# A change to a kernel

A Trainium2 kernel in Tile for eight cores. Each change is traced through the code before it is run; then its result is given, and at the end why.

## The reference

~~~python
import numpy as np
import jax
import jax.numpy as jnp
def _softmax(x, axis=-1):
    return jax.nn.softmax(x, axis=axis)
def _gelu(x):
    return jax.nn.gelu(x, approximate=True)
def _silu(x):
    return jax.nn.silu(x)
def _sigmoid(x):
    return jax.nn.sigmoid(x)
def _layernorm(x, axis=-1, eps=1e-05):
    m = jnp.mean(x, axis=axis, keepdims=True)
    v = jnp.var(x, axis=axis, keepdims=True)
    return (x - m) / jnp.sqrt(v + eps)
def _scatter_add(tgt, idx, src, axis=0):
    return tgt.at[idx].add(src)
def _segment_sum(src, seg, n):
    return jax.ops.segment_sum(src, seg, n)
kernel_name = 'mk_adj_ffn_d1_adj_r2_20ecc3'
def setup_float32(seed: int=0):
    np.random.seed(seed)
    _w = jnp.asarray
    def _rec_inputs():
        import jax
        import jax.numpy as jnp
        _gk = jax.random.key(0)
        x = -0.0005207 + 1.001 * jax.random.normal(jax.random.fold_in(_gk, 1), (128, 128, 128), jnp.float32)
        _w = (1.0 + jnp.arange(128, dtype=jnp.float32)) ** (-0.5)
        _w = _w / _w.mean()
        _pij = jnp.clip(0.03125 * _w[:, None] * _w[None, :], 0.0, 1.0)
        _a = jax.random.uniform(jax.random.fold_in(_gk, 2), (128, 128, 128)) < _pij
        _a = jnp.logical_or(_a, jnp.swapaxes(_a, -1, -2))
        _a = jnp.logical_or(_a, jnp.eye(128, dtype=bool))
        _af = _a.astype(jnp.float32)
        _af = _af * jax.random.uniform(jax.random.fold_in(_gk, 3), (128, 128, 128), jnp.float32, 0.05, 1)
        adj = _af
        return (x, adj)
    x, adj = _rec_inputs()
    def _L0_gnn_setup():
        import jax, jax.numpy as jnp
        import numpy as np
        EPS = 1e-07
        key = jax.random.key(0)
        k1, k2, k3, k4, k5 = jax.random.split(key, 5)
        B, L, D, U = (8, 512, 128, 128)
        seq_data = jax.random.normal(k1, (B, L, D), dtype=jnp.float32)
        graph = jax.random.uniform(k2, (B, L, L), dtype=jnp.float32)
        scale = 1.0 / np.sqrt(D)
        e_weight = jax.random.normal(k3, (D, U), dtype=jnp.float32) * scale
        Wx = jax.random.normal(k4, (U, U), dtype=jnp.float32) * scale
        Wh = jax.random.normal(k5, (U, U), dtype=jnp.float32) * scale
        b = jnp.zeros((U,), dtype=jnp.float32)
        return {'seq_data': seq_data, 'graph': graph, 'e_weight': e_weight, 'Wx': Wx, 'Wh': Wh, 'b': b}
    _L0_gnn_all = _L0_gnn_setup()
    _L0_gnn_in = {k: v for k, v in _L0_gnn_all.items() if k in ('e_weight', 'Wx', 'Wh', 'b')}
    del _L0_gnn_all
    def _L0_ffn_setup():
        import jax, jax.numpy as jnp
        import numpy as np
        B, S, H, F, E, K = (8, 2048, 128, 256, 16, 2)
        EPS = 1e-05
        key = jax.random.key(0)
        ks = jax.random.split(key, 9)
        sc = 0.02
        return {'x': jax.random.normal(ks[0], (B, S, H), dtype=jnp.float32), 'gate_w': jax.random.normal(ks[1], (H, E), dtype=jnp.float32) * sc, 'gate_b': jnp.zeros((E,), dtype=jnp.float32), 'w1': jax.random.normal(ks[2], (E, H, F), dtype=jnp.float32) * sc, 'b1': jnp.zeros((E, F), dtype=jnp.float32), 'w2': jax.random.normal(ks[3], (E, F, H), dtype=jnp.float32) * sc, 'b2': jnp.zeros((E, H), dtype=jnp.float32), 'gamma': jnp.ones((H,), dtype=jnp.float32), 'beta': jnp.zeros((H,), dtype=jnp.float32)}
    _L0_ffn_all = _L0_ffn_setup()
    _L0_ffn_in = {k: v for k, v in _L0_ffn_all.items() if k in ('gate_w', 'gate_b', 'w1', 'b1', 'w2', 'b2', 'gamma', 'beta')}
    del _L0_ffn_all
    return {'x': x, 'adj': adj, 'L0_gnn_e_weight': _L0_gnn_in['e_weight'], 'L0_gnn_Wx': _L0_gnn_in['Wx'], 'L0_gnn_Wh': _L0_gnn_in['Wh'], 'L0_gnn_b': _L0_gnn_in['b'], 'L0_ffn_gate_w': _L0_ffn_in['gate_w'], 'L0_ffn_gate_b': _L0_ffn_in['gate_b'], 'L0_ffn_w1': _L0_ffn_in['w1'], 'L0_ffn_b1': _L0_ffn_in['b1'], 'L0_ffn_w2': _L0_ffn_in['w2'], 'L0_ffn_b2': _L0_ffn_in['b2'], 'L0_ffn_gamma': _L0_ffn_in['gamma'], 'L0_ffn_beta': _L0_ffn_in['beta']}
def reference_float32(x, adj, L0_gnn_e_weight, L0_gnn_Wx, L0_gnn_Wh, L0_gnn_b, L0_ffn_gate_w, L0_ffn_gate_b, L0_ffn_w1, L0_ffn_b1, L0_ffn_w2, L0_ffn_b2, L0_ffn_gamma, L0_ffn_beta):
    import jax
    import jax.numpy as jnp
    def _L0_gnn_ref(seq_data, graph, e_weight, Wx, Wh, b):
        import jax, jax.numpy as jnp
        import numpy as np
        EPS = 1e-07
        beta = jnp.einsum('bld,du->blu', seq_data, e_weight)
        norm = jnp.maximum(jnp.sum(graph, axis=2), EPS)
        beta = beta / norm[:, :, None]
        agg = jnp.einsum('blu,blm->bmu', beta, graph)
        B, L, U = agg.shape
        h0 = jnp.zeros((B, U), dtype=agg.dtype)
        def step(h, x):
            h = jnp.tanh(x @ Wx + h @ Wh + b)
            return (h, h)
        _, ys = jax.lax.scan(step, h0, jnp.swapaxes(agg, 0, 1))
        return jnp.swapaxes(ys, 0, 1)
    def _L0_ffn_ref(x, gate_w, gate_b, w1, b1, w2, b2, gamma, beta):
        import jax, jax.numpy as jnp
        import numpy as np
        B, S, H, F, E, K = (8, 2048, 128, 256, 16, 2)
        EPS = 1e-05
        gate_logits = x @ gate_w + gate_b
        topk_vals, topk_idx = jax.lax.top_k(gate_logits, K)
        topk_w = jax.nn.softmax(topk_vals, axis=-1)
        h = jax.nn.relu(jnp.einsum('bsh,ehf->bsef', x, w1) + b1)
        expert_out = jnp.einsum('bsef,efh->bseh', h, w2) + b2
        sel = jnp.take_along_axis(expert_out, topk_idx[:, :, :, None], axis=2)
        moe = jnp.sum(topk_w[..., None] * sel, axis=2)
        y = x + moe
        mu = jnp.mean(y, axis=-1, keepdims=True)
        var = jnp.var(y, axis=-1, keepdims=True)
        return (y - mu) / jnp.sqrt(var + EPS) * gamma + beta
    x = x + _L0_gnn_ref(_layernorm(x, axis=-1), adj, L0_gnn_e_weight, L0_gnn_Wx, L0_gnn_Wh, L0_gnn_b)
    x = x + _L0_ffn_ref(_layernorm(x, axis=-1), L0_ffn_gate_w, L0_ffn_gate_b, L0_ffn_w1, L0_ffn_b1, L0_ffn_w2, L0_ffn_b2, L0_ffn_gamma, L0_ffn_beta)
    return x
_drawn_inputs = setup_float32
def setup_float32(seed=0):
    import zlib
    import numpy as np
    out = dict(_drawn_inputs(seed))
    spreads = {'L0_gnn_b': (0.0, 0.1),
     'L0_ffn_gate_b': (0.0, 0.1),
     'L0_ffn_b1': (0.0, 0.8),
     'L0_ffn_b2': (0.0, 0.267),
     'L0_ffn_gamma': (1.0, 0.2),
     'L0_ffn_beta': (0.0, 0.1)}
    factors = {'L0_ffn_w1': 3.836, 'L0_ffn_w2': 3.031}
    for name, (base, spread) in spreads.items():
        noise = np.random.default_rng([zlib.crc32(name.encode()), seed]).standard_normal(out[name].shape)
        drawn = base * np.exp(spread * noise) if base else spread * noise
        out[name] = jnp.asarray(drawn.astype(out[name].dtype))
    for name, factor in factors.items():
        out[name] = (out[name] * factor).astype(out[name].dtype)
    return out
def setup_inputs():
    return {k: jnp.asarray(v).astype(jnp.bfloat16) for k, v in setup_float32(0).items()}
def reference(**inputs):
    out = reference_float32(**{k: v.astype(jnp.float32) for k, v in inputs.items()})
    return jax.tree.map(lambda v: v.astype(jnp.bfloat16), out)
~~~

## The kernel

This version passes the check below.

~~~python
import contextlib
from concourse import mybir, masks
import concourse.bass as bass
BF = mybir.dt.bfloat16
F32 = mybir.dt.float32
ALU = mybir.AluOpType
ACTF = mybir.ActivationFunctionType
ENG = mybir.EngineType
NB = 16
L = 128
D = 128
NE = 16
S = 8
NCH = L // S
SP_ = 32
NA = 10
NXP = 5
NSEM = 16
def input_shard_spec():
    cores = ("core_a", "core_b", "hbm")
    return {"x": (cores, None, None), "adj": (cores, None, None)}
def kernel(tc, ins, outs):
    nc = tc.nc
    x, adj = ins["x"], ins["adj"]
    out = outs[0]
    st = contextlib.ExitStack()
    with st:
        st.enter_context(tc.manual_schedule())
        cst = st.enter_context(tc.tile_pool(name="cst", bufs=1))
        wk = st.enter_context(tc.tile_pool(name="wk", bufs=3))
        big = st.enter_context(tc.tile_pool(name="big", bufs=3))
        hp = st.enter_context(tc.tile_pool(name="hp", bufs=5))
        dr = st.enter_context(tc.tile_pool(name="dr", bufs=3, space=bass.MemoryType.DRAM))
        ppx = st.enter_context(tc.tile_pool(name="ppx", bufs=2, space=bass.MemoryType.PSUM))
        ppz = st.enter_context(tc.tile_pool(name="ppz", bufs=3, space=bass.MemoryType.PSUM))
        ppo = st.enter_context(tc.tile_pool(name="ppo", bufs=2, space=bass.MemoryType.PSUM))
        ppt = st.enter_context(tc.tile_pool(name="ppt", bufs=1, space=bass.MemoryType.PSUM))
        x_l = cst.tile([128, NB, D], BF, name="x_l")
        g_l = cst.tile([128, NB, L], BF, name="g_l")
        ew = cst.tile([128, 128], BF, name="ew")
        wx = cst.tile([128, 128], BF, name="wx")
        wh = cst.tile([128, 128], BF, name="wh")
        bvec = cst.tile([128, 1], BF, name="bvec")
        gw = cst.tile([128, NE], BF, name="gw")
        b2 = cst.tile([128, D], BF, name="b2")
        gam = cst.tile([128, D], BF, name="gam")
        bet = cst.tile([128, D], BF, name="bet")
        gbt = cst.tile([128, NE], BF, name="gbt")
        w1 = cst.tile([128, NE, 256], BF, name="w1")
        w1a = cst.tile([128, NE, 256], BF, name="w1a")
        x_t = cst.tile([128, NCH, D], BF, name="x_t")
        w2 = cst.tile([128, NE, 2, D], BF, name="w2")
        def ld_x(c):
            def f():
                nc.sync.dma_start(out=x_t[:, c, :], in_=x[:, c * S:(c + 1) * S, :].rearrange("b t d -> b (t d)"))
            return f
        for q in range(4):
            bs = slice(q * 4, q * 4 + 4)
            nc.sync.dma_start(out=x_l[:, bs, :], in_=x[bs].rearrange("b l d -> l b d"))
            nc.sync.dma_start(out=g_l[:, bs, :], in_=adj[bs].rearrange("b l d -> l b d"))
        nc.scalar.dma_start(out=ew[:], in_=ins["L0_gnn_e_weight"][:, :])
        nc.scalar.dma_start(out=wx[:], in_=ins["L0_gnn_Wx"][:, :])
        warm = cst.tile([128, 1], F32, name="warm")
        nc.vector.memset(warm[:], 0.0)
        nc.scalar.activation(warm[:], warm[:], ACTF.Tanh)
        nc.sync.dma_start(out=wh[:], in_=ins["L0_gnn_Wh"][:, :])
        nc.sync.dma_start(out=bvec[:], in_=ins["L0_gnn_b"][:].rearrange("(p o) -> p o", o=1))
        nc.sync.dma_start(out=w1[:], in_=ins["L0_ffn_w1"].rearrange("e h f -> h e f"))
        nc.sync.dma_start(out=gw[:], in_=ins["L0_ffn_gate_w"][:, :])
        for c in range(4):
            ld_x(c)()
        nc.sync.dma_start(out=w1a[127:128, :, :], in_=ins["L0_ffn_b1"].rearrange("(o e) f -> o e f", o=1))
        nc.sync.dma_start(out=gbt[:], in_=ins["L0_ffn_gate_b"][:].partition_broadcast(128))
        nc.sync.dma_start(out=bet[:], in_=ins["L0_ffn_beta"][:].partition_broadcast(128))
        nc.sync.dma_start(out=w2[:], in_=ins["L0_ffn_w2"].rearrange("e (a p) h -> p e a h", p=128))
        nc.vector.memset(b2[:], 0.0)
        nc.sync.dma_start(out=b2[0:NE, :], in_=ins["L0_ffn_b2"][:, :])
        nc.sync.dma_start(out=gam[:], in_=ins["L0_ffn_gamma"][:].partition_broadcast(128))
        for c in range(4, NCH):
            ld_x(c)()
        idf = cst.tile([128, 128], F32, name="idf")
        masks.make_identity(nc, idf[:])
        half = cst.tile([128, 4], F32, name="half")
        nc.gpsimd.memset(half[:], 0.5)
        nhalf = cst.tile([128, 1], F32, name="nhalf")
        nc.gpsimd.memset(nhalf[:], -0.5)
        h0 = cst.tile([128, NB], BF, name="h0")
        nc.vector.memset(h0[:], 0.0)
        ones = cst.tile([128, 512], BF, name="ones")
        nc.vector.memset(ones[:], 1.0)
        Gp = [cst.tile([128, 128], BF, name=f"Gp{i}") for i in range(2)]
        xa = [cst.tile([128, 128], BF, name=f"xa{i}") for i in range(2)]
        for i in range(2):
            nc.vector.memset(Gp[i][:], 0.0)
            nc.vector.memset(xa[i][:], 1.0)
        cmat = cst.tile([128, 128], BF, name="cmat")
        nc.vector.tensor_scalar(cmat[:], idf[:], 1.0 / 128, None, ALU.subtract)
        idb = cst.tile([128, 128], BF, name="idb")
        nc.vector.tensor_copy(idb[:], idf[:])
        amat = cst.tile([128, 128], BF, name="amat")
        nc.gpsimd.affine_select(out=amat[:], in_=idb[:], compare_op=ALU.is_ge, fill=-1.0, base=126,
                                pattern=[[0, 128]], channel_multiplier=-1)
        rmat = cst.tile([128, 128], BF, name="rmat")
        nc.vector.tensor_copy(rmat[:], idb[:])
        nc.vector.memset(rmat[:, 127:128], -1.0)
        nc.gpsimd.affine_select(out=rmat[:], in_=rmat[:], compare_op=ALU.is_ge, fill=0.0, base=126,
                                pattern=[[0, 128]], channel_multiplier=-1)
        bdiag = cst.tile([128, 128], BF, name="bdiag")
        igh = cst.tile([128, 128 + NE], BF, name="igh")
        nc.vector.tensor_copy(igh[:, 0:128], idf[:])
        gl = cst.tile([128, NE], BF, name="gl")
        W = cst.tile([128, 128], BF, name="W")
        xT = cst.tile([128, NCH, 128], BF, name="xT")
        P_sb = cst.tile([128, L, NB], BF, name="P_sb")
        def rsq(o, v):
            nc.gpsimd.tensor_scalar(o, v, 1e-5, None, ALU.add)
            nc.gpsimd.tensor_tensor(o, o, nhalf[:], ALU.pow)
        pst = {}
        def fuse_w():
            p_e = ppt.tile([128, 128], F32, name="pt", tag="pt")
            nc.tensor.matmul(p_e[:], lhsT=ew[:], rhs=cmat[:], start=True, stop=True)
            ewT = cst.tile([128, 128], BF, name="ewT")
            nc.scalar.copy(ewT[:], p_e[:])
            p_w = ppt.tile([128, 128], F32, name="pt", tag="pt")
            nc.tensor.matmul(p_w[:], lhsT=ewT[:], rhs=wx[:], start=True, stop=True)
            nc.scalar.copy(W[:], p_w[:])
        def prep_stats(q):
            mv = wk.tile([128, 4, 2], F32, name="mv", bufs=4)
            sums = wk.tile([128, 4], F32, name="sums", bufs=4)
            rs = wk.tile([128, 4], F32, name="rs", bufs=4)
            pst[q] = mv, sums, rs
            stt = wk.tile([128, 4, 6], F32, name="stt", bufs=4)
            for j in range(4):
                nc.vector.bn_stats(stt[:, j, :], x_l[:, q * 4 + j, :])
            for j in range(4):
                nc.vector.bn_aggr(mv[:, j, :], stt[:, j, :])
            nc.gpsimd.tensor_scalar(rs[:], mv[:, :, 1], 1e-5, None, ALU.add)
            nc.gpsimd.tensor_tensor(rs[:], rs[:], half[:], ALU.pow)
            for j in range(4):
                junk = wk.tile([128, L], BF, name="junk")
                nc.scalar.activation(junk[:], g_l[:, q * 4 + j, :], ACTF.Copy, accum_out=sums[:, j:j + 1])
        def prep_agg(q):
            bs = slice(q * 4, q * 4 + 4)
            mv, sums, rs = pst[q]
            ri = wk.tile([128, 4], F32, name="ri", bufs=4)
            nc.vector.scalar_tensor_tensor(ri[:], sums[:], 1e-7, rs[:], ALU.max, ALU.mult)
            rr = wk.tile([128, 4], F32, name="rr", bufs=4)
            nc.vector.reciprocal(rr[:], ri[:])
            pz = ppz.tile([128, 4, 128], F32, name="pz", tag="pz")
            xs = wk.tile([128, 4, D], BF, name="xs", bufs=4)
            nc.vector.tensor_tensor(xs[:], x_l[:, bs, :], rr[:].unsqueeze(2).to_broadcast([128, 4, D]), ALU.mult)
            for j in range(4):
                nc.tensor.matmul(pz[:, j, :], lhsT=xs[:, j, :], rhs=g_l[:, q * 4 + j, :], start=True, stop=True)
            if q < 3:
                nc.scalar.copy(P_sb[:, :, bs], pz[:].rearrange("p b m -> p m b"))
            else:
                nc.scalar.copy(P_sb[:, 0:SP_, bs], pz[:, :, 0:SP_].rearrange("p b m -> p m b"))
                nc.vector.tensor_copy(P_sb[:, SP_:, bs], pz[:, :, SP_:].rearrange("p b m -> p m b"))
        yT = {}
        psx = {}
        def scan_bias(k):
            def f():
                p = ppx.tile([128, SP_, NB], F32, name="px", tag="px")
                psx[k] = p
                nc.tensor.matmul(p[:], lhsT=bdiag[:], rhs=ones[:], start=True, stop=False, skip_group_check=True)
            return f
        def scan_pre(k, lo=0, hi=SP_):
            def f():
                nc.tensor.matmul(psx[k][:, lo:hi, :], lhsT=W[:], rhs=P_sb[:, k * SP_ + lo:k * SP_ + hi, :],
                                 start=False, stop=False, skip_group_check=True)
            return f
        prep_stats(0)
        prep_stats(1)
        fuse_w()
        prep_agg(0)
        prep_stats(2)
        prep_agg(1)
        prep_stats(3)
        nc.vector.tensor_scalar(bdiag[:], idf[:], bvec[:, 0:1], None, ALU.mult)
        scan_bias(0)()
        prep_agg(2)
        prep_agg(3)
        units = []
        def add(key, fn):
            units.append((key, len(units), fn))
        def aug_gate():
            p = ppt.tile([128, NE], F32, name="pt", tag="pt")
            nc.tensor.matmul(p[:], lhsT=cmat[:], rhs=gw[:], start=True, stop=True)
            nc.vector.tensor_copy(igh[:, 128:], p[:])
            nc.vector.tensor_tensor(gl[:], p[:], igh[:, 128:], ALU.subtract)
        augp = {}
        def aug_w1(e):
            def f():
                augp[e] = ppz.tile([128, 256], F32, name="pz", tag="pz")
                nc.tensor.matmul(augp[e][:], lhsT=amat[:], rhs=w1[:, e, :], start=True, stop=True)
            return f
        def aug_w1b(e):
            def f():
                nc.scalar.copy(w1a[0:127, e, :], augp[e][0:127, :])
            return f
        def tr_x(i):
            def f():
                p = ppz.tile([128, 4, 128], BF, name="pz", tag="pz")
                for j in range(4):
                    nc.tensor.transpose(p[:, j, :], x_t[:, 4 * i + j, :], idb[:])
                nc.vector.tensor_copy(xT[:, 4 * i:4 * i + 4, :], p[:])
            return f
        def scan_step(t):
            def f():
                c, tl = divmod(t, S)
                if tl == 0:
                    yT[c] = big.tile([128, NB, S], BF, name="yT", bufs=5)
                if t == 0:
                    hprev = h0[:]
                else:
                    pc, ptl = divmod(t - 1, S)
                    hprev = yT[pc][:, :, ptl]
                ps = psx[t // SP_][:, t % SP_, :]
                nc.tensor.matmul(ps, lhsT=wh[:], rhs=hprev, start=False, stop=True, skip_group_check=True)
            return f
        def scan_act(t):
            def f():
                c, tl = divmod(t, S)
                nc.scalar.activation(yT[c][:, :, tl], psx[t // SP_][:, t % SP_, :], ACTF.Tanh)
            return f
        TF = 5.0
        G8 = TF / 8
        ev = [dr.tile([8, 128, D], BF, name=f"ev{c}", bufs=1) for c in range(NCH)]
        osb = [cst.tile([128, D], BF, name=f"osb{c}") for c in range(NCH)]
        env = {c: {} for c in range(NCH)}
        cc = st.enter_context(tc.collective(replica_groups=[list(range(8))],
                                            shared_outs=[e[:] for e in ev], sems=NSEM))
        def stage_a(c, ab):
            e_ = env[c]
            def a0():
                p = ppt.tile([128, 128 + NE], F32, name="pt", tag="pt")
                yf = yT[c][:].rearrange("p b t -> p (b t)")
                pg = p[:, 128:]
                nc.tensor.matmul(p[:], lhsT=yf, rhs=igh[:], start=True, stop=False, skip_group_check=True)
                nc.tensor.matmul(pg, lhsT=yf, rhs=gl[:], start=False, stop=False, skip_group_check=True)
                nc.tensor.matmul(pg, lhsT=xT[:, c, :], rhs=igh[:, 128:], start=False, stop=False, skip_group_check=True)
                nc.tensor.matmul(pg, lhsT=xT[:, c, :], rhs=gl[:], start=False, stop=True, skip_group_check=True)
                e_["p"] = p
            def a1():
                x1 = e_["x1"] = wk.tile([128, D], F32, name="x1", bufs=3)
                nc.vector.tensor_tensor(x1[:], e_["p"][:, 0:128], x_t[:, c, :], ALU.add)
            def a1b():
                pg = e_["pg"] = wk.tile([128, NE], F32, name="pg")
                nc.scalar.copy(pg[:], e_["p"][:, 128:])
            def a2():
                stt = e_["st"] = wk.tile([128, 6], F32, name="st1")
                nc.vector.bn_stats(stt[:], e_["x1"][:])
            def a3():
                mv = e_["mv"] = wk.tile([128, 2], F32, name="mv1")
                nc.vector.bn_aggr(mv[:], e_["st"][:])
            def a4():
                r = e_["r"] = wk.tile([128, 1], F32, name="r1")
                rsq(r[:], e_["mv"][:, 1:2])
            def a4b():
                e_["x1b"] = wk.tile([128, D], F32, name="x1b", bufs=6)
                nc.gpsimd.tensor_tensor(e_["x1b"][:], e_["x1"][:], bet[:], ALU.add)
            def a5():
                lg = e_["lg"] = wk.tile([128, NE], F32, name="lg")
                nc.vector.scalar_tensor_tensor(lg[:], e_["pg"][:], e_["r"][:, 0:1], gbt[:], ALU.mult, ALU.add)
            def a6():
                mx = e_["mx"] = wk.tile([128, 8], F32, name="mx")
                nc.vector.max(mx[:], e_["lg"][:])
            def a7():
                nc.vector.tensor_scalar(xa[c % 2][:, 0:127], e_["x1"][:, 0:127], e_["mv"][:, 0:1], e_["r"][:, 0:1],
                                        ALU.subtract, ALU.mult)
            def a8():
                ctr = e_["ctr"] = wk.tile([128, 1], F32, name="ctr")
                mx = e_["mx"]
                nc.vector.tensor_scalar(ctr[:], mx[:, 0:1], mx[:, 1:2], -0.5, ALU.add, ALU.mult)
            def a9():
                msk = e_["msk"] = wk.tile([128, NE], F32, name="msk")
                nc.vector.tensor_scalar(msk[:], e_["lg"][:], e_["mx"][:, 1:2], 0.5, ALU.is_ge, ALU.mult)
            def a10():
                th = e_["th"] = wk.tile([128, NE], F32, name="th")
                nc.scalar.activation(th[:], e_["lg"][:], ACTF.Tanh, bias=e_["ctr"][:, 0:1])
            def a11():
                nc.vector.scalar_tensor_tensor(Gp[c % 2][:, 0:NE], e_["th"][:], 1.0, e_["msk"][:], ALU.add, ALU.mult)
            def a12():
                p2 = ppt.tile([128, 128], BF, name="pt", tag="pt")
                nc.tensor.transpose(p2[:], xa[c % 2][:], idb[:])
                e_["p2"] = p2
            def a13():
                e_["xaT"] = big.tile([128, 128], BF, name="xaT", bufs=5)
                nc.scalar.copy(e_["xaT"][:], e_["p2"][:])
            def a14():
                p = ppt.tile([128, 128], BF, name="pt", tag="pt")
                nc.tensor.transpose(p[:], Gp[c % 2][:], idb[:])
                e_["p3"] = p
            def a15():
                e_["GT"] = big.tile([128, 128], BF, name="GT", bufs=5)
                nc.vector.tensor_copy(e_["GT"][:], e_["p3"][:])
            def a16():
                wbc = e_["wbc"] = big.tile([128, NE, 128], BF, name="wbc", bufs=3)
                scr = dr.tile([NE, 128], BF, name="scr")
                nc.sync.dma_start(out=scr[:], in_=e_["GT"][0:NE, :])
                nc.sync.dma_start(out=wbc[:].rearrange("p e t -> p (e t)"),
                                  in_=scr[:].rearrange("e t -> (e t)").partition_broadcast(128))
            fast = ((0.05, a0), (0.4, a1), (0.38, a1b), (0.65, a2), (0.95, a3), (1.15, a4), (1.9, a4b), (2.1, a5),
                    (2.35, a6), (2.4, a7), (2.7, a8), (2.75, a9), (2.95, a10), (2.9, a12), (3.2, a13), (3.4, a11),
                    (3.6, a14), (3.8, a15), (4.1, a16))
            slots = ((0.7, a0), (2.0, a1), (1.15, a1b), (2.35, a2), (2.87, a3), (3.1, a4), (8.1, a4b), (4.4, a5),
                     (4.75, a6), (4.9, a7), (5.32, a8), (5.5, a9), (6.05, a10), (5.6, a12), (6.4, a13), (7.15, a11),
                     (7.6, a14), (8.05, a15), (8.4, a16))
            for (d, f), (ds, _) in zip(fast, slots):
                add(ab + d if c < 3 else ab + G8 * (ds - 0.3), f)
        def XS(c, i):
            def f():
                if i == 0:
                    env[c]["xs"] = big.tile([128, NA, 128], BF, name="xse", bufs=3)
                en, a, b = ((nc.gpsimd, 0, 2), (nc.gpsimd, 2, NXP), (nc.vector, NXP, NA))[i]
                en.tensor_tensor(env[c]["xs"][:, a:b, :], env[c]["wbc"][:, a:b, :],
                                 env[c]["xaT"][:].unsqueeze(1).to_broadcast([128, b - a, 128]), ALU.mult)
            return f
        ga = []
        for i in range(0, NA, 2):
            ga.append(("A", [(i, 0), (i, 1), (i + 1, 0), (i + 1, 1)]))
        d0 = NA
        gd = [("D", [(d0 + k, 0) for k in range(4)]), ("D", [(d0 + k, 1) for k in range(4)]),
              ("D", [(d0 + 4, 0), (d0 + 5, 0), (d0 + 4, 1), (d0 + 5, 1)])]
        groups = [gd[0], ga[0], gd[1], ga[1], ga[2], gd[2], ga[3], ga[4]]
        def Z(c, g, k):
            def f():
                kind, blk = groups[g]
                e_ = env[c]
                if k == 0:
                    e_["pz", g] = ppz.tile([128, 4, 128], F32, name="pz", tag="pz")
                    e_["h", g] = hp.tile([128, 4, 128], BF, name="h")
                pz, h = e_["pz", g], e_["h", g]
                lo, hi = 2 * k, 2 * k + 2
                for j in range(lo, hi):
                    e, f_ = blk[j]
                    rhs = e_["xaT"][:] if kind == "D" else e_["xs"][:, e, :]
                    nc.tensor.matmul(pz[:, j, :], lhsT=w1a[:, e, f_ * 128:(f_ + 1) * 128], rhs=rhs,
                                     start=True, stop=True)
            return f
        def RELU(c, g, k):
            def f():
                kind, blk = groups[g]
                e_ = env[c]
                pz, h = e_["pz", g], e_["h", g]
                e0 = blk[0][0]
                if kind == "A":
                    nc.scalar.activation(h[:, 2 * k:2 * k + 2, :], pz[:, 2 * k:2 * k + 2, :], ACTF.Relu)
                elif blk[0][1] != blk[3][1]:
                    nc.vector.scalar_tensor_tensor(h[:, 2 * k:2 * k + 2, :], pz[:, 2 * k:2 * k + 2, :], 0.0,
                                                   e_["wbc"][:, e0:e0 + 2, :], ALU.max, ALU.mult)
                elif k == 0:
                    nc.vector.scalar_tensor_tensor(h[:], pz[:], 0.0, e_["wbc"][:, e0:e0 + 4, :], ALU.max, ALU.mult)
            return f
        def M2(c, g, k):
            def f():
                kind, blk = groups[g]
                e_ = env[c]
                if g == 0 and k == 0:
                    e_["po"] = ppo.tile([128, D], F32, name="po")
                po = e_["po"][:]
                if g == 0 and k == 0:
                    nc.tensor.matmul(po, lhsT=e_["GT"][:], rhs=b2[:], start=True, stop=False, skip_group_check=True)
                    nc.tensor.matmul(po, lhsT=e_["xaT"][:], rhs=rmat[:], start=False, stop=False,
                                     skip_group_check=True)
                h = e_["h", g]
                for j in (2 * k, 2 * k + 1):
                    e, f_ = blk[j]
                    nc.tensor.matmul(po, lhsT=h[:, j, :], rhs=w2[:, e, f_, :],
                                     start=False, stop=(g == 7 and j == 3), skip_group_check=True)
            return f
        def stage_o(c, lb):
            e_ = env[c]
            def l0():
                y2 = e_["y2"] = wk.tile([128, D], F32, name="y2")
                nc.scalar.copy(y2[:], e_["po"][:])
            def l1():
                stt = e_["st2"] = wk.tile([128, 6], F32, name="st2")
                nc.vector.bn_stats(stt[:], e_["y2"][:])
            def l2():
                mv = e_["mv2"] = wk.tile([128, 2], F32, name="mv2")
                nc.vector.bn_aggr(mv[:], e_["st2"][:])
            def l3():
                r = e_["r2"] = wk.tile([128, 1], F32, name="r2")
                rsq(r[:], e_["mv2"][:, 1:2])
            def l4():
                o1 = e_["o1"] = wk.tile([128, D], F32, name="o1")
                nc.vector.scalar_tensor_tensor(o1[:], e_["y2"][:], e_["mv2"][:, 0:1], gam[:],
                                               ALU.subtract, ALU.mult)
            def l5():
                nc.vector.scalar_tensor_tensor(osb[c][:], e_["o1"][:], e_["r2"][:, 0:1], e_["x1b"][:],
                                               ALU.mult, ALU.add)
            for d, f in ((11.3, l0), (12.0, l1), (12.62, l2), (13.7, l4), (13.3, l3), (15.3, l5), (16.4, SEND(c)),
                         (24.5, STORE(c))):
                add(lb + G8 * d, f)
        pend = {}
        def SEND(c):
            def f():
                k = c * NSEM // NCH
                pend[k] = pend.get(k, 0) + cc.remote_dma_broadcast_einops(
                    ev[c][:], osb[c][:], remote_sem=cc.sems[k], repeat="R p f -> S R p f")
                if c == NCH - 1 or (c + 1) * NSEM // NCH != k:
                    cc.wait_inc(cc.sems[k], pend[k], acquire=[ev[d][:] for d in range(NCH) if d * NSEM // NCH == k])
            return f
        def STORE(c):
            def f():
                nc.sync.dma_start(out=out[:, c * S:(c + 1) * S, :].rearrange("n t d -> n (t d)"),
                                  in_=ev[c][:].rearrange("r (b t) d -> (r b) (t d)", t=S))
            return f
        T0 = 0.455
        f0 = S * T0 + 9.8
        n0 = int(f0 / T0)
        def slot(x):
            return f0 + G8 * x
        def ts(n):
            if n <= n0:
                return n * T0
            return slot((n - n0) * 21.47 / 24 if n < n0 + 24 else n - n0 - 2.53)
        add(-0.5, scan_pre(0, 0, 8))
        add(-0.1, scan_pre(0, 8, SP_))
        add(-0.05, aug_gate)
        for i in range(4):
            add(-0.06 + i * 4.5, tr_x(i))
        for i in range(16):
            add(ts(i) + 0.05, aug_w1((i + 10) % 16))
            add(ts(i) + 0.32, aug_w1b((i + 10) % 16))
        for k in range(1, L // SP_):
            add(ts(k * SP_) - 6, scan_bias(k))
            add(ts(k * SP_) - 5, scan_pre(k))
        for t in range(L):
            add(ts(t), scan_step(t))
            add(ts(t) + (0.2 if t <= n0 else 0.41 * G8), scan_act(t))
        for c in range(NCH):
            fb = f0 + c * TF
            ab = ts((c + 1) * S) + 0.35 * c if c < 3 else ts(c * S + 7) + 0.83 * G8
            stage_a(c, ab)
            for i in range(2):
                add(fb - G8 * (1.2 - i if c < 3 else 3.55 - 2.15 * i), XS(c, i))
            add(fb - 0.25 * G8, XS(c, 2))
            for g in range(8):
                for k in range(2):
                    add(fb + G8 * (g + 1.02 + 0.42 * k), RELU(c, g, k))
                    add(fb + G8 * (g + k / 2), Z(c, g, k))
                    add(fb + G8 * (g + 3.25 + k / 2), M2(c, g, k))
            stage_o(c, fb)
        units.sort(key=lambda u: (u[0], u[1]))
        for _, _, fn in units:
            fn()
~~~

## The check

Each version is built for the chip and then run in the instruction-level simulator with its race detector on. The run must end, and the outputs must be finite and agree with the reference within bounds. A version can fail by a data race, a semaphore race, a deadlock, NaN or inf, wrong values, a read of memory that it has not written, or a refusal by the build. The simulator fills memory that was never written with NaN and refuses most reads of bytes that still belong to an earlier tile. Tile gives a tile its slot at its first write; tiles of one tag take their slots in the order in which the code first writes them, while other ready work may be reordered; a deadlock over slots is found when the kernel is built. The race detector takes semaphore waits and drains, with what follows from them, as order. Queue order serves between TensorE's matmuls and transposes, except in the row-tile case below; on another engine it does not order a compute instruction's write after an earlier compute instruction's read, whatever the distance. It also counts as data races, when nothing orders them, two engines on one PSUM bank and 32-partition quadrant, reads included; two matmuls from different row tiles of one tiling mode into one bank and quadrant; and two Pool instructions in which different Q7 cores both read or both write the same 16 partitions, the cores being counted from each operand's start partition. A wait on an engine's compute instruction covers its earlier compute instructions. Most reads of SBUF or PSUM bytes last written under another tensor's name are refused, padding included.

## Change 1, to the kernel above

~~~diff
--- before.py
+++ after.py
@@ -76,7 +76,7 @@
         nc.vector.memset(b2[:], 0.0)
         nc.sync.dma_start(out=b2[0:NE, :], in_=ins["L0_ffn_b2"][:, :])
         nc.sync.dma_start(out=gam[:], in_=ins["L0_ffn_gamma"][:].partition_broadcast(128))
-        for c in range(4, NCH):
+        for c in range(4, 8):
             ld_x(c)()
         idf = cst.tile([128, 128], F32, name="idf")
         masks.make_identity(nc, idf[:])
@@ -300,10 +300,10 @@
                 nc.sync.dma_start(out=scr[:], in_=e_["GT"][0:NE, :])
                 nc.sync.dma_start(out=wbc[:].rearrange("p e t -> p (e t)"),
                                   in_=scr[:].rearrange("e t -> (e t)").partition_broadcast(128))
-            fast = ((0.05, a0), (0.4, a1), (0.38, a1b), (0.65, a2), (0.95, a3), (1.15, a4), (1.9, a4b), (2.1, a5),
+            fast = ((0.05, a0), (0.4, a1), (0.64, a1b), (0.65, a2), (0.95, a3), (1.15, a4), (1.9, a4b), (2.1, a5),
                     (2.35, a6), (2.4, a7), (2.7, a8), (2.75, a9), (2.95, a10), (2.9, a12), (3.2, a13), (3.4, a11),
                     (3.6, a14), (3.8, a15), (4.1, a16))
-            slots = ((0.7, a0), (2.0, a1), (1.15, a1b), (2.35, a2), (2.87, a3), (3.1, a4), (8.1, a4b), (4.4, a5),
+            slots = ((0.7, a0), (2.0, a1), (3.05, a1b), (2.35, a2), (2.87, a3), (3.1, a4), (8.1, a4b), (4.4, a5),
                      (4.75, a6), (4.9, a7), (5.32, a8), (5.5, a9), (6.05, a10), (5.6, a12), (6.4, a13), (7.15, a11),
                      (7.6, a14), (8.05, a15), (8.4, a16))
             for (d, f), (ds, _) in zip(fast, slots):
@@ -420,7 +420,9 @@
         add(-0.1, scan_pre(0, 8, SP_))
         add(-0.05, aug_gate)
         for i in range(4):
-            add(-0.06 + i * 4.5, tr_x(i))
+            add(-0.06 if i == 0 else 8.4 + 1.82 * (i - 1) + 9 * (i // 2), tr_x(i))
+        for c in range(8, NCH):
+            add(ts(c * S // 2 + 8), ld_x(c))
         for i in range(16):
             add(ts(i) + 0.05, aug_w1((i + 10) % 16))
             add(ts(i) + 0.32, aug_w1b((i + 10) % 16))
~~~

### Trace

1. Hunks in order.
   - The prologue loop `for c in range(4, NCH)` becomes `range(4, 8)`. Chunks 8..15 of `x_t` are no longer loaded there.
   - `a1b` moves from 0.38 to 0.64 in `fast` and from 1.15 to 3.05 in `slots`. It reads the `pt` PSUM tile and writes `pg`.
   - `tr_x(i)` gets new keys. It reads `x_t[:, 4i..4i+3]`, uses a `pz` slot, and writes `xT`.
   - New units `ld_x(c)`, c = 8..15, sit at `ts(c * S // 2 + 8)`. Each is a sync DMA into `x_t[:, c, :]`.

2. `a1b`: is the copy still ahead of its reader and of the next `pt` tile?
   - In `slots`, `a5` reads `pg` at 4.4 and `a12` takes the next `pt` at 5.6, both after 3.05. In `fast` the same two sit at 2.1 and 2.9, after 0.64.
   - `pt` has one slot, and a0 is followed by a1 and a1b before any later first write of that chunk.
   - The order of the two readers of `e_["p"]` flips: `a1` on Vector (2.0, or 0.4) now precedes `a1b` on Scalar. They share a bank, and the Trainium skill says two engines on one bank and quadrant collide, reads included.
   - Tile serializes any same-bank pair of two engines within one tensor, so `a1b` waits on `a1`, which is traced earlier. Nothing in `a1` depends on `a1b`, so no cycle forms.

3. Constants for the sort. `T0` = 0.455, `f0` = 8*0.455 + 9.8 = 13.44, `n0` = int(29.54) = 29, `G8` = 0.625. For 29 < n < 53, `ts(n)` = 13.44 + 0.625*(n-29)*21.47/24 = 13.44 + 0.5591*(n-29).

4. Keys of `tr_x`, from `-0.06 if i == 0 else 8.4 + 1.82 * (i - 1) + 9 * (i // 2)`.
   - i=0: -0.06.
   - i=1: 8.4.
   - i=2: 8.4 + 1.82 + 9 = 19.22.
   - i=3: 8.4 + 3.64 + 9 = 21.04.

5. Keys of the moved loads. `c * S // 2 + 8` is 4c + 8.
   - c=8: n=40, key 13.44 + 6.15 = 19.59.
   - c=9: n=44, key 21.83.
   - c=10: n=48, key 24.06.
   - c=11: n=52, key 26.30.
   - c=12: n=56, which is past 53, so `slot(56-29-2.53)` = 13.44 + 15.29 = 28.73.
   - c=15: n=68, so `slot(36.47)` = 36.23.

6. Does each transpose come after the loads it reads?
   - tr_x(0) reads chunks 0..3 and tr_x(1) reads chunks 4..7. Both sets are loaded by prologue DMAs, so they are written first.
   - tr_x(2) at 19.22 executes `nc.tensor.transpose(p[:, j, :], x_t[:, 4 * i + j, :], idb[:])` for chunks 8, 9, 10 and 11. The earliest of these loads is at 19.59 and the latest at 26.30.
   - tr_x(3) at 21.04 reads chunks 12..15, loaded from 28.73 to 36.23.
   - `units.sort` orders by key and then each function is called, so both transposes are traced before every one of their loads.

7. Could Tile's tracking still put the load first? The read is recorded before the write, so the dependency is a write-after-read: the DMA waits for the transpose, not the reverse. No other line writes `x_t[:, 8:]`. The only writer is `ld_x`, and the prologue now stops at chunk 7. `x_t` has its slot from the first chunk load, so the tile is placed, but columns 8..15 hold memory never written, NaN in the simulator.

8. Consequence downstream. `xT[:, 8:12, :]` would receive the unwritten contents through `tensor_copy(xT..., p[:])`. No later transpose repairs it, since each `tr_x(i)` is added once. `a0` for c=8 feeds `xT[:, c, :]` into the gate columns, so the logits would be NaN. The offending read itself comes earlier, at the Tensor transposes of tr_x(2).

9. Remaining places.
   - `a1` for c=8 reads `x_t[:, 8, :]` at a key above `ts(71)` = `slot(39.47)` = 38.11, after the load at 19.59. The residual path is therefore ordered.
   - The `pz` slots: tr_x(2) takes one among the Z groups and its only reader, the Vector copy, follows in the same function, so no new hold arises.
   - tr_x(1) at 8.4 comes after the last `aug_w1b`, at 6.825 + 0.32, and well before `a0` of c=4.
   - The moved DMAs stay on the sync queue and keep their shapes. No new semaphore is named.

10. Weighing. The `a1b` move closes by bank tracking and order. The load move fails on every schedule: the first transpose of tr_x(2) reads chunk 8 of `x_t` before any write. The first fault expected is a read of never-written memory. The NaN that would follow in the logits is the same fault seen later, so E is the nearest alternative.

Verdict before the run: it reads memory that it has not written, or goes out of bounds (chance of passing: 3 in 100).

### Result

The version produced NaN or inf.

~~~text
concourse.bass_interp.WorkerFailure: Worker process crashed during simulation: 1 (exit code 1), 2 (exit code 1), 3 (exit code 1), 4 (exit code 1), 5 (exit code 1), 6 (exit code 1), 7 (exit code 1), 8 (exit code 1)
Worker 1 raised bass_rust.NonfiniteError: pz_809 has 65536 nan elements, 100%
(The other workers' errors are in this exception's `raised`, and on stderr.)
~~~

## Trying a fix

Step 6 found this: `tr_x(2)` and `tr_x(3)` precede every load they read. `pz_809` is likely the tile of `tr_x(2)`, whose 128 x 4 x 128 elements are the 65536 NaNs. The load index, 4c + 8, must start from chunk 8.

~~~diff
--- before.py
+++ after.py
@@ -423,5 +423,5 @@
             add(-0.06 if i == 0 else 8.4 + 1.82 * (i - 1) + 9 * (i // 2), tr_x(i))
         for c in range(8, NCH):
-            add(ts(c * S // 2 + 8), ld_x(c))
+            add(ts((c - 8) * S // 2 + 8), ld_x(c))
         for i in range(16):
             add(ts(i) + 0.05, aug_w1((i + 10) % 16))
~~~

The eight loads now sit at n = 8, 12, up to 36, with keys 3.64 to 17.35. All precede 19.22 and 21.04, so both transposes read written columns. No tile or slot is added. Some loads queue behind the `a16` DMAs, whose waits lead back only to chunks loaded in the prologue. The remaining risk is a fault in the moved `a1b` that the NaN hid, and bank tracking makes that unlikely. Chance of passing: 91 in 100.

The patched version passed the check.

The run confirms that loads keyed before the transposes end the NaN; the patched version was not run on a chip. The patch cures the fault and keeps the moved `a1b`, the new `tr_x` keys and the loads as units, though they are traced earlier than the change had them. "The load index, 4c + 8, must start from chunk 8" is too strict: later `tr_x` keys, between the last load and `a0`, would also give the order.

## Why change 1 failed

The deciding rule comes from the code and from Tile's tracking: a read traced before the write gives the write a wait on the read, never the reverse. The simulator fills the unwritten bytes of `x_t` with NaN. In the passing kernel, `for c in range(4, NCH)` put every load ahead of the units.

On a chip (not run) the run would be harmed: the transposes would take whatever SBUF held, and the gate matmuls on `xT[:, c, :]` would pick experts from it in chunks 8 to 15.

The trace in hindsight. Step 6 decided it, and step 7 supplied the missing wait direction. The keys, recounted, agree, as does `ts(71)` = 38.11, above which `a1` of chunk 8 lies.

Step 10 is false on where the fault surfaces: "The first fault expected is a read of never-written memory", with "The NaN that would follow in the logits". The read was not refused, and the message reports NaN already in a `pz` tile, ahead of the logits of chunk 8. The cause is the one the trace found.

No second fault showed. The patched version keeps the moved `a1b` and the new `tr_x` keys and passes, which settles both for the check. No step rested on left-out lines.

To carry over. When loads become units sorted by key, work out each load's key and the key of every unit that reads the same slice. A read traced before its only write never waits for it.
